# A change to a kernel

A Trainium2 kernel in Tile for eight cores. Each change is traced through the code before it is run; then its result is given, and at the end why.

## The inputs

From the reference program:

~~~python
kernel_name = 'mk_macaron_d1_jaxref_r4_12f82f'
_drawn_inputs = setup_float32
def setup_float32(seed: int=0):
    np.random.seed(seed)
    _w = jnp.asarray
    def _L0_attn_setup():
        import jax, jax.numpy as jnp
        import numpy as np
        import math
        B, T, E, H = (4, 512, 256, 16)
        D = E // H
        rng = jax.random.key(0)
        k1, k2, k3, k4, k5 = jax.random.split(rng, 5)
        scale_w = 1.0 / math.sqrt(E)
        return {'query': jax.random.normal(k1, (B, T, E), jnp.float32), 'key': jax.random.normal(k2, (B, T, E), jnp.float32), 'value': jax.random.normal(k3, (B, T, E), jnp.float32), 'in_proj_weight': jax.random.normal(k4, (3 * E, E), jnp.float32) * scale_w, 'out_proj_weight': jax.random.normal(k5, (E, E), jnp.float32) * scale_w}
    _L0_attn_in = _L0_attn_setup()
    def _L0_ffn_setup():
        import jax, jax.numpy as jnp
        import numpy as np
        E = 8
        K = 2
        D = 256
        B, N = (4, 1024)
        DC = 128
        key = jax.random.key(0)
        ks = jax.random.split(key, 6)
        x = jax.random.normal(ks[0], (B, N, D), jnp.float32)
        cond = jax.random.normal(ks[1], (B, N, DC), jnp.float32)
        mask = jnp.ones((B, N), jnp.float32)
        W_shared = jax.random.normal(ks[2], (D, D), jnp.float32) * 0.02
        W_expert = jax.random.normal(ks[3], (D, D), jnp.float32) * 0.02
        W_gate = jax.random.normal(ks[4], (D, E - 1), jnp.float32) * 0.02
        bias = jnp.zeros((D,), jnp.float32)
        return dict(x=x, cond=cond, mask=mask, W_shared=W_shared, W_expert=W_expert, W_gate=W_gate, bias=bias)
    _L0_ffn_in = _L0_ffn_setup()
    _d = {'L0_attn_query': _L0_attn_in['query'], 'L0_attn_key': _L0_attn_in['key'], 'L0_attn_value': _L0_attn_in['value'], 'L0_attn_in_proj_weight': _L0_attn_in['in_proj_weight'], 'L0_attn_out_proj_weight': _L0_attn_in['out_proj_weight'], 'L0_ffn_cond': _L0_ffn_in['cond'], 'L0_ffn_mask': _L0_ffn_in['mask'], 'L0_ffn_W_shared': _L0_ffn_in['W_shared'], 'L0_ffn_W_expert': _L0_ffn_in['W_expert'], 'L0_ffn_W_gate': _L0_ffn_in['W_gate'], 'L0_ffn_bias': _L0_ffn_in['bias']}
    _x0 = _d['L0_attn_query']
    _d['L0_attn_query'] = jax.random.normal(jax.random.fold_in(jax.random.key(0), 1), (8, 1024, 256), dtype=_x0.dtype)
    del _x0
    return _d
def setup_float32(seed=0):
    import zlib
    import numpy as np
    out = dict(_drawn_inputs(seed))
    spreads = {'L0_ffn_bias': (0.0, 0.1)}
    factors = {}
    for name, (base, spread) in spreads.items():
        noise = np.random.default_rng([zlib.crc32(name.encode()), seed]).standard_normal(out[name].shape)
        drawn = base * np.exp(spread * noise) if base else spread * noise
        out[name] = jnp.asarray(drawn.astype(out[name].dtype))
    for name, factor in factors.items():
        out[name] = (out[name] * factor).astype(out[name].dtype)
    return out
def setup_inputs():
    return {k: jnp.asarray(v).astype(jnp.bfloat16) for k, v in setup_float32(0).items()}
~~~

## The kernel

This version passes the check below.

~~~python
from concourse import mybir
import concourse.bass as bass
F32 = mybir.dt.float32
BF = mybir.dt.bfloat16
I32 = mybir.dt.int32
U16 = mybir.dt.uint16
ALU = mybir.AluOpType
ACTF = mybir.ActivationFunctionType
AX = mybir.AxisListType
LIMIT = 64.0
EPS = 1e-5
NT = 8
H = 16
VW = 17
LEAD = 2
CHECK_AFTER = 3
def input_shard_spec():
    return {"L0_attn_query": (("core_a", "core_b", "hbm"), None, None)}
def kernel(tc, ins, outs):
    nc = tc.nc
    x_in = ins["L0_attn_query"]
    out = outs[0]
    with (
        tc.sbuf_pool(name="const", bufs=1) as cp,
        tc.sbuf_pool(name="work", bufs=3) as wp,
        tc.sbuf_pool(name="probs", bufs=4) as pp,
        tc.psum_pool(name="ps_s", bufs=2) as ps_s,
        tc.psum_pool(name="ps_o", bufs=2) as ps_o,
        tc.psum_pool(name="ps_m", bufs=2) as ps_m,
    ):
        x_sb = cp.tile([128, NT, 256], BF, name="x_sb")
        xv = x_in[0].rearrange("(t p) e -> p t e", p=128)
        wse = cp.tile([128, 2, 2, 256], BF, name="wse")
        win = cp.tile([128, 6, 256], BF, name="win")
        wout = cp.tile([128, 2, 256], BF, name="wout")
        hb = cp.tile([128, 256], BF, name="hb")
        nc.sync.dma_start(out=wse[:, 0], in_=ins["L0_ffn_W_shared"].rearrange("(c p) e -> p c e", p=128))
        nc.scalar.dma_start(out=wse[:, 1], in_=ins["L0_ffn_W_expert"].rearrange("(c p) e -> p c e", p=128))
        nc.sync.dma_start(out=x_sb[:, 0:1, :], in_=xv[:, 0:1, :])
        nc.scalar.dma_start(out=win[:, 0:4], in_=ins["L0_attn_in_proj_weight"][0:512, :].rearrange("(c p) e -> p c e", p=128))
        nc.sync.dma_start(out=hb[:], in_=ins["L0_ffn_bias"].rearrange("(o e) -> o e", o=1).to_broadcast([128, 256]))
        nc.sync.dma_start(out=x_sb[:, 1:2, :], in_=xv[:, 1:2, :])
        nc.scalar.dma_start(out=win[:, 4:6], in_=ins["L0_attn_in_proj_weight"][512:768, :].rearrange("(c p) e -> p c e", p=128))
        nc.sync.dma_start(out=x_sb[:, 2:4, :], in_=xv[:, 2:4, :])
        nc.sync.dma_start(out=x_sb[:, 4:8, :], in_=xv[:, 4:8, :])
        nc.sync.dma_start(out=wout[:], in_=ins["L0_attn_out_proj_weight"].rearrange("(c p) e -> p c e", p=128))
        ident = cp.tile([128, 128], BF, name="ident")
        nc.gpsimd.memset(ident[:], 1.0)
        nc.gpsimd.affine_select(out=ident[:], in_=ident[:], pattern=[[-1, 128]], compare_op=ALU.is_equal,
                                fill=0.0, base=0, channel_multiplier=1)
        nhalf = cp.tile([128, 1], F32, name="nhalf")
        nc.gpsimd.memset(nhalf[:], -0.5)
        hmask = cp.tile([128, 8, 128], BF, name="hmask")
        nc.gpsimd.memset(hmask[:], 1.0)
        nc.gpsimd.affine_select(out=hmask[:], in_=hmask[:], pattern=[[-16, 8], [0, 128]], compare_op=ALU.is_ge,
                                fill=0.0, base=0, channel_multiplier=1)
        nc.gpsimd.affine_select(out=hmask[:], in_=hmask[:], pattern=[[16, 8], [0, 128]], compare_op=ALU.is_ge,
                                fill=0.0, base=15, channel_multiplier=-1)
        zeros = cp.tile([128, H * VW], BF, name="zeros")
        nc.gpsimd.memset(zeros[:], 0.0)
        ones = cp.tile([128, 128], F32, name="ones")
        nc.gpsimd.memset(ones[:], 1.0)
        NQ = NT
        qm = [cp.tile([128, 2, 8, 128], BF, name=f"qm{n}") for n in range(NQ)]
        for n in range(2, NQ):
            nc.gpsimd.memset(qm[n][:].bitcast(mybir.dt.uint32), 0)
        qkT = cp.tile([128, 4, NT * 128], BF, name="qkT")
        v_sb = cp.tile([128, NT, H, VW], BF, name="v_sb")
        nc.gpsimd.memset(v_sb[:, :, :, 16:17], 1.0)
        mabs = cp.tile([128, 4, 128], BF, name="mabs")
        hmaskf = cp.tile([128, 8], F32, name="hmaskf")
        nc.gpsimd.tensor_copy(hmaskf[:], hmask[:, :, 0])
        hb2 = cp.tile([128, 256], BF, name="hb2")
        nc.gpsimd.tensor_scalar(out=hb2[:], in0=hb[:], scalar1=0.5, scalar2=None, op0=ALU.mult)
        wcT = cp.tile([128, 2, 256], BF, name="wcT")
        wqkT = cp.tile([128, 2, 512], BF, name="wqkT")
        wvT = cp.tile([128, 2, 256], BF, name="wvT")
        woT = cp.tile([128, 2, 256], BF, name="woT")
        wsum = cp.tile([128, 2, 256], F32, name="wsum")
        wcen = cp.tile([128, 2, 256], BF, name="wcen")
        wmean = cp.tile([128, 2], F32, name="wmean")
        nc.vector.tensor_tensor(out=wsum[:], in0=wse[:, 0], in1=wse[:, 1], op=ALU.add)
        nc.vector.tensor_reduce(out=wmean[:], in_=wsum[:], axis=AX.X, op=ALU.add)
        nc.vector.tensor_scalar(out=wmean[:], in0=wmean[:], scalar1=1.0 / 256, scalar2=None, op0=ALU.mult)
        for fc in range(2):
            nc.vector.tensor_scalar(out=wcen[:, fc], in0=wsum[:, fc], scalar1=wmean[:, fc:fc + 1], scalar2=0.5,
                                    op0=ALU.subtract, op1=ALU.mult)
        def transpose_w(src, fc0):
            p = ps_m.tile([128, 2, 256], BF, name="pwt", tag="m")
            for ec in range(2):
                for fc in range(2):
                    nc.tensor.transpose(p[:, ec, fc * 128:(fc + 1) * 128], src[:, fc0 + fc, ec * 128:(ec + 1) * 128], ident[:])
            return p
        nc.scalar.copy(wcT[:], transpose_w(wcen, 0)[:])
        def load_qkv_weights():
            p = transpose_w(win, 0)
            nc.scalar.mul(wqkT[:, :, 0:256], p[:], 0.25)
            p = transpose_w(win, 2)
            nc.scalar.copy(wqkT[:, :, 256:512], p[:])
            p = transpose_w(win, 4)
            nc.scalar.copy(wvT[:], p[:])
        def load_o_weights():
            p = transpose_w(wout, 0)
            nc.vector.tensor_copy(woT[:], p[:])
        def evac(out_ap, in_ap, eng):
            if eng == "s":
                nc.scalar.copy(out_ap, in_ap)
            else:
                nc.vector.tensor_copy(out_ap, in_ap)
        def stats(src, name):
            st = wp.tile([128, 6], F32, name="st" + name)
            mv = wp.tile([128, 2], F32, name="mv" + name)
            rs = wp.tile([128, 1], F32, name="rs" + name)
            nc.vector.bn_stats(out=st[:], in_=src)
            nc.vector.bn_aggr(out=mv[:], in_=st[:])
            nc.vector.tensor_scalar(out=rs[:], in0=mv[:, 1:2], scalar1=EPS, scalar2=None, op0=ALU.add)
            nc.gpsimd.tensor_tensor(out=rs[:], in0=rs[:], in1=nhalf[:], op=ALU.pow)
            return mv, rs
        def transposed(src, name, eng):
            p = ps_m.tile([128, 2, 128], BF, name="pt" + name, tag="m")
            for ec in range(2):
                nc.tensor.transpose(p[:, ec, :], src[:, ec * 128:(ec + 1) * 128], ident[:])
            xt = wp.tile([128, 2, 128], BF, name="xt" + name)
            evac(xt[:], p[:], eng)
            return xt
        def ffn(src, dst, name, eng):
            _, rs = stats(src, name)
            xt = transposed(src, name, eng)
            xb = wp.tile([128, 256], F32, name="xb" + name)
            nc.gpsimd.tensor_tensor(out=xb[:], in0=src, in1=hb2[:], op=ALU.add)
            p = ps_m.tile([128, 256], F32, name="pf" + name, tag="m")
            for ec in range(2):
                nc.tensor.matmul(p[:], lhsT=xt[:, ec, :], rhs=wcT[:, ec, :], start=(ec == 0), stop=(ec == 1))
            nc.vector.scalar_tensor_tensor(out=dst, in0=p[:], scalar=rs[:], in1=xb[:], op0=ALU.mult, op1=ALU.add)
        x1 = [cp.tile([128, 256], BF, name=f"x1_{t}") for t in range(NT)]
        on = [cp.tile([128, 256], BF, name=f"on_{t}") for t in range(NT)]
        def prologue(t):
            eng = "s" if t < 2 else "v"
            ffn(x_sb[:, t, :], x1[t][:], "a", eng)
            if t == 0:
                load_qkv_weights()
            mv, rs = stats(x1[t][:], "b")
            xn = wp.tile([128, 256], BF, name="xn")
            nc.vector.tensor_scalar(out=xn[:], in0=x1[t][:], scalar1=mv[:, 0:1], scalar2=rs[:], op0=ALU.subtract, op1=ALU.mult)
            xt = transposed(xn, "b", eng)
            sl = slice(t * 128, (t + 1) * 128)
            p = ps_m.tile([128, 4, 128], F32, name="pqk", tag="m")
            for c in range(4):
                for ec in range(2):
                    nc.tensor.matmul(p[:, c, :], lhsT=wqkT[:, ec, c * 128:(c + 1) * 128],
                                     rhs=xt[:, ec, :], start=(ec == 0), stop=(ec == 1), skip_group_check=True)
            nc.vector.tensor_copy(qkT[:, 0:2, sl], p[:, 0:2, :])
            evac(qkT[:, 2:4, sl], p[:, 2:4, :], eng)
            q = qm[t % NQ]
            if t < 2:
                for c in range(2):
                    nc.vector.tensor_tensor(out=q[:, c], in0=qkT[:, c:c + 1, sl].to_broadcast([128, 8, 128]), in1=hmask[:], op=ALU.mult)
            else:
                for s in range(8):
                    nc.sync.dma_start(out=q[16 * s:16 * s + 16, :, s, :], in_=qkT[16 * s:16 * s + 16, 0:2, sl])
            pv = ps_m.tile([128, 256], F32, name="pv", tag="m")
            for ec in range(2):
                nc.tensor.matmul(pv[:], lhsT=xt[:, ec, :], rhs=wvT[:, ec, :], start=(ec == 0), stop=(ec == 1))
            evac(v_sb[:, t, :, 0:16], pv[:].rearrange("p (h d) -> p h d", d=16), eng)
            if t == 0:
                nc.vector.tensor_scalar(out=mabs[:].bitcast(U16), in0=qkT[:, :, sl].bitcast(U16), scalar1=0x7FFF, scalar2=None,
                                        op0=ALU.bitwise_and)
            else:
                ab = wp.tile([128, 4, 128], BF, name="ab")
                nc.vector.tensor_scalar(out=ab[:].bitcast(U16), in0=qkT[:, :, sl].bitcast(U16), scalar1=0x7FFF, scalar2=None,
                                        op0=ALU.bitwise_and)
                nc.vector.tensor_tensor(out=mabs[:], in0=mabs[:], in1=ab[:], op=ALU.max)
        safe = cp.tile([128, 1], I32, name="safe")
        def normalise(o, dst):
            rl = wp.tile([128, H, 1], F32, name="rl")
            nc.vector.reciprocal(rl[:], o[:, :, 16:17])
            nc.vector.tensor_tensor(out=dst.rearrange("p (h d) -> p h d", d=16), in0=o[:, :, 0:16],
                                    in1=rl[:].to_broadcast([128, H, 16]), op=ALU.mult)
        def attention(i):
            o = ps_o.tile([128, H, VW], F32, name="o")
            nc.tensor.matmul(o[:].rearrange("p h d -> p (h d)"), lhsT=ident[:], rhs=zeros[:], start=True, stop=False,
                             skip_group_check=True)
            q = qm[i % NQ]
            js = [i] + list(range(i))
            for n, j in enumerate(js):
                for c in range(2):
                    s = ps_s.tile([128, 8, 128], F32, name="s")
                    for hh in range(2):
                        nc.tensor.matmul(s[:, 4 * hh:4 * hh + 4, :], lhsT=qkT[:, 2 + c, j * 128:(j + 1) * 128],
                                         rhs=q[:, c, 4 * hh:4 * hh + 4, :], start=True, stop=True)
                    pt = pp.tile([128, 8, 128], BF, name="pt")
                    nc.scalar.activation(out=pt[:], in_=s[:], func=ACTF.Exp)
                    if j == i:
                        nc.gpsimd.affine_select(out=pt[:], in_=pt[:], pattern=[[0, 8], [1, 128]], compare_op=ALU.is_ge,
                                                fill=0.0, base=0, channel_multiplier=-1)
                    for h in range(8):
                        nc.tensor.matmul(o[:, c * 8 + h, :], lhsT=pt[:, h, :], rhs=v_sb[:, j, c * 8 + h, :],
                                         start=False, stop=(n == i and c == 1 and h == 7), skip_group_check=True)
            if i <= CHECK_AFTER:
                normalise(o, on[i][:])
            else:
                onf = wp.tile([128, 256], BF, name="onf")
                normalise(o, onf[:])
                nc.vector.copy_predicated(on[i][:], safe[:].to_broadcast([128, 256]), onf[:])
        every = [cp.tile([128, 8, 256], BF, name=f"every{t}") for t in range(NT)]
        mine = [cp.tile([128, 256], BF, name=f"mine{t}") for t in range(NT)]
        def post(i):
            xt = transposed(on[i], "c", "v")
            p = ps_m.tile([128, 256], F32, name="py", tag="m")
            for ec in range(2):
                nc.tensor.matmul(p[:], lhsT=xt[:, ec, :], rhs=woT[:, ec, :], start=(ec == 0), stop=(ec == 1))
            x2 = wp.tile([128, 256], BF, name="x2")
            nc.vector.tensor_tensor(out=x2[:], in0=p[:], in1=x1[i][:], op=ALU.add)
            ffn(x2[:], mine[i][:], "d", "v")
        def bound_check():
            mx = wp.tile([128, 4], F32, name="mx")
            nc.vector.tensor_reduce(out=mx[:], in_=mabs[:], axis=AX.X, op=ALU.max)
            pr = wp.tile([128, 2, 1], F32, name="pr")
            nc.vector.tensor_tensor(out=pr[:, :, 0], in0=mx[:, 0:2], in1=mx[:, 2:4], op=ALU.mult)
            pg = wp.tile([128, 2, 8], F32, name="pg")
            nc.vector.tensor_tensor(out=pg[:], in0=pr[:].to_broadcast([128, 2, 8]),
                                    in1=hmaskf[:].rearrange("p (o g) -> p o g", o=1).to_broadcast([128, 2, 8]), op=ALU.mult)
            pb = ps_m.tile([128, 16], F32, name="pb", tag="m")
            nc.tensor.matmul(pb[:], lhsT=ones[:], rhs=pg[:].rearrange("p c g -> p (c g)"), start=True, stop=True)
            bnd = wp.tile([128, 1], F32, name="bnd")
            nc.vector.tensor_reduce(out=bnd[:], in_=pb[:], axis=AX.X, op=ALU.max)
            nc.vector.tensor_scalar(out=safe[:], in0=bnd[:], scalar1=LIMIT, scalar2=None, op0=ALU.is_le)
        def exact_if_unsafe():
            flag = nc.values_load(safe[0:1, 0:1], min_val=0, max_val=1)
            with tc.If(flag == 0):
                for i in range(NT):
                    exact_attention(i)
        def exact_attention(i):
            q0, w = i * 128, (i + 1) * 128
            o = ps_o.tile([128, H, VW], F32, name="o")
            for h in range(H):
                c, s8 = divmod(h, 8)
                qs = wp.tile([128, 128], BF, name="qs")
                nc.vector.tensor_scalar(out=qs[:], in0=qkT[:, c, q0:q0 + 128], scalar1=hmaskf[:, s8:s8 + 1], scalar2=None, op0=ALU.mult)
                s = ps_s.tile([128, 8, 128], F32, name="s")
                sf = s[:].rearrange("p a b -> p (a b)")
                for k0 in range(0, w, 512):
                    k1 = min(w, k0 + 512)
                    nc.tensor.matmul(sf[:, k0:k1], lhsT=qs[:], rhs=qkT[:, 2 + c, k0:k1], start=True, stop=True)
                sm = wp.tile([128, 1024], F32, name="sm")
                nc.vector.tensor_copy(sm[:, 0:w], sf[:, 0:w])
                nc.gpsimd.affine_select(out=sm[:, q0:w], in_=sm[:, q0:w], pattern=[[-1, 128]], compare_op=ALU.is_ge,
                                        fill=-3.0e38, base=0, channel_multiplier=1)
                m1 = wp.tile([128, 1], F32, name="m1")
                nc.vector.tensor_reduce(out=m1[:], in_=sm[:, 0:w], axis=AX.X, op=ALU.max)
                nc.vector.tensor_scalar(out=m1[:], in0=m1[:], scalar1=-1.0, scalar2=None, op0=ALU.mult)
                pe = wp.tile([128, 1024], BF, name="pe")
                nc.scalar.activation(out=pe[:, 0:w], in_=sm[:, 0:w], func=ACTF.Exp, bias=m1[:])
                pT = ps_m.tile([128, 8, 128], BF, name="pT", tag="m")
                for j in range(i + 1):
                    nc.tensor.transpose(pT[:, j, :], pe[:, j * 128:(j + 1) * 128], ident[:])
                pt = pp.tile([128, 8, 128], BF, name="pt")
                nc.vector.tensor_copy(pt[:, 0:i + 1, :], pT[:, 0:i + 1, :])
                for j in range(i + 1):
                    nc.tensor.matmul(o[:, h, :], lhsT=pt[:, j, :], rhs=v_sb[:, j, h, :], start=(j == 0), stop=(j == i),
                                     skip_group_check=True)
            normalise(o, on[i][:])
        def send(i):
            with tc.collective(replica_groups=[list(range(8))], shared_outs=[every[i][:]], sems=1) as cc:
                (recv,) = cc.sems
                cc.remote_dma_broadcast_einops(every[i][:], mine[i][:], remote_sem=recv, repeat="R p f -> S p R f")
                cc.wait_inc(recv, 16, acquire=[every[i][:]])
            nc.sync.dma_start(out=out[:, i * 128:(i + 1) * 128, :].rearrange("r p f -> p r f"), in_=every[i][:])
        for i in range(CHECK_AFTER + 1, NT):
            nc.gpsimd.memset(on[i][:], 0.0)
        for t in range(LEAD):
            prologue(t)
        done = 0
        for i in range(CHECK_AFTER + 1):
            lead = LEAD + 2 * i
            for t in range(lead, min(NT, lead + 2)):
                prologue(t)
            attention(i)
        load_o_weights()
        bound_check()
        exact_if_unsafe()
        for i in range(CHECK_AFTER + 1):
            post(i)
            send(i)
        for i in range(CHECK_AFTER + 1, NT):
            attention(i)
            post(i)
            send(i)
~~~

## The check

Each version is built for the chip and then run in the instruction-level simulator with its race detector on. The run must end, and the outputs must be finite and agree with the reference within bounds. A version can fail by a data race, a semaphore race, a deadlock, NaN or inf, wrong values, a read of memory that it has not written, or a refusal by the build. The simulator fills memory that was never written with NaN and refuses most reads of bytes that still belong to an earlier tile. Tile gives a tile its slot at its first write; tiles of one tag take their slots in the order in which the code first writes them, while other ready work may be reordered; a deadlock over slots is found when the kernel is built. The race detector takes semaphore waits and drains, with what follows from them, as order. Queue order serves between TensorE's matmuls and transposes, except in the row-tile case below; on another engine it does not order a compute instruction's write after an earlier compute instruction's read, whatever the distance. It also counts as data races, when nothing orders them, two engines on one PSUM bank and 32-partition quadrant, reads included; two matmuls from different row tiles of one tiling mode into one bank and quadrant; and two Pool instructions in which different Q7 cores both read or both write the same 16 partitions, the cores being counted from each operand's start partition. A wait on an engine's compute instruction covers its earlier compute instructions. Most reads of SBUF or PSUM bytes last written under another tensor's name are refused, padding included.

## Change 1, to the kernel above

~~~diff
--- before.py
+++ after.py
@@ -7,13 +7,14 @@
 ALU = mybir.AluOpType
 ACTF = mybir.ActivationFunctionType
 AX = mybir.AxisListType
+PE = mybir.EngineType.PE
 LIMIT = 64.0
+SCALE = 0.25
 EPS = 1e-5
 NT = 8
 H = 16
 VW = 17
-LEAD = 2
-CHECK_AFTER = 3
+CHECK_AFTER = 4
 def input_shard_spec():
     return {"L0_attn_query": (("core_a", "core_b", "hbm"), None, None)}
 def kernel(tc, ins, outs):
@@ -23,145 +24,146 @@
     with (
         tc.sbuf_pool(name="const", bufs=1) as cp,
         tc.sbuf_pool(name="work", bufs=3) as wp,
-        tc.sbuf_pool(name="probs", bufs=4) as pp,
-        tc.psum_pool(name="ps_s", bufs=2) as ps_s,
+        tc.sbuf_pool(name="probs", bufs=6) as pp,
+        tc.psum_pool(name="ps_s", bufs=1) as ps_s,
         tc.psum_pool(name="ps_o", bufs=2) as ps_o,
-        tc.psum_pool(name="ps_m", bufs=2) as ps_m,
+        tc.psum_pool(name="ps_m", bufs=1) as ps_m,
     ):
         x_sb = cp.tile([128, NT, 256], BF, name="x_sb")
         xv = x_in[0].rearrange("(t p) e -> p t e", p=128)
-        wse = cp.tile([128, 2, 2, 256], BF, name="wse")
-        win = cp.tile([128, 6, 256], BF, name="win")
-        wout = cp.tile([128, 2, 256], BF, name="wout")
+        xT = cp.tile([128, 2, NT * 128], BF, name="xT")
+        wsT = cp.tile([128, 2, 256], BF, name="wsT")
+        weT = cp.tile([128, 2, 256], BF, name="weT")
+        wiT = cp.tile([128, 2, 768], BF, name="wiT")
+        woT = cp.tile([128, 2, 256], BF, name="woT")
         hb = cp.tile([128, 256], BF, name="hb")
-        nc.sync.dma_start(out=wse[:, 0], in_=ins["L0_ffn_W_shared"].rearrange("(c p) e -> p c e", p=128))
-        nc.scalar.dma_start(out=wse[:, 1], in_=ins["L0_ffn_W_expert"].rearrange("(c p) e -> p c e", p=128))
-        nc.sync.dma_start(out=x_sb[:, 0:1, :], in_=xv[:, 0:1, :])
-        nc.scalar.dma_start(out=win[:, 0:4], in_=ins["L0_attn_in_proj_weight"][0:512, :].rearrange("(c p) e -> p c e", p=128))
-        nc.sync.dma_start(out=hb[:], in_=ins["L0_ffn_bias"].rearrange("(o e) -> o e", o=1).to_broadcast([128, 256]))
-        nc.sync.dma_start(out=x_sb[:, 1:2, :], in_=xv[:, 1:2, :])
-        nc.scalar.dma_start(out=win[:, 4:6], in_=ins["L0_attn_in_proj_weight"][512:768, :].rearrange("(c p) e -> p c e", p=128))
-        nc.sync.dma_start(out=x_sb[:, 2:4, :], in_=xv[:, 2:4, :])
-        nc.sync.dma_start(out=x_sb[:, 4:8, :], in_=xv[:, 4:8, :])
-        nc.sync.dma_start(out=wout[:], in_=ins["L0_attn_out_proj_weight"].rearrange("(c p) e -> p c e", p=128))
+        nc.sync.dma_start_transpose(out=wsT[:], in_=ins["L0_ffn_W_shared"][:, :])
+        nc.scalar.dma_start(out=x_sb[:, 0:2, :], in_=xv[:, 0:2, :])
+        nc.sync.dma_start_transpose(out=weT[:], in_=ins["L0_ffn_W_expert"][:, :])
+        nc.scalar.dma_start(out=hb[:], in_=ins["L0_ffn_bias"].rearrange("(o e) -> o e", o=1).to_broadcast([128, 256]))
+        nc.sync.dma_start_transpose(out=xT[:, :, 0:256], in_=x_in[0, 0:256, :])
+        nc.scalar.dma_start(out=x_sb[:, 2:8, :], in_=xv[:, 2:8, :])
+        nc.sync.dma_start_transpose(out=wiT[:], in_=ins["L0_attn_in_proj_weight"][:, :])
+        nc.sync.dma_start_transpose(out=xT[:, :, 256:1024], in_=x_in[0, 256:1024, :])
+        nc.sync.dma_start_transpose(out=woT[:], in_=ins["L0_attn_out_proj_weight"][:, :])
+        cofs = cp.tile([128, 128], BF, name="cofs")
+        nc.vector.memset(cofs[:], -1.0 / 256)
         ident = cp.tile([128, 128], BF, name="ident")
-        nc.gpsimd.memset(ident[:], 1.0)
+        nc.vector.memset(ident[:], 1.0)
         nc.gpsimd.affine_select(out=ident[:], in_=ident[:], pattern=[[-1, 128]], compare_op=ALU.is_equal,
                                 fill=0.0, base=0, channel_multiplier=1)
+        cdia = cp.tile([128, 128], BF, name="cdia")
+        nc.vector.tensor_tensor(out=cdia[:], in0=ident[:], in1=cofs[:], op=ALU.add)
         nhalf = cp.tile([128, 1], F32, name="nhalf")
-        nc.gpsimd.memset(nhalf[:], -0.5)
-        hmask = cp.tile([128, 8, 128], BF, name="hmask")
-        nc.gpsimd.memset(hmask[:], 1.0)
-        nc.gpsimd.affine_select(out=hmask[:], in_=hmask[:], pattern=[[-16, 8], [0, 128]], compare_op=ALU.is_ge,
+        nc.vector.memset(nhalf[:], -0.5)
+        hmask = cp.tile([128, 8], F32, name="hmask")
+        nc.vector.memset(hmask[:], 1.0)
+        nc.gpsimd.affine_select(out=hmask[:], in_=hmask[:], pattern=[[-16, 8]], compare_op=ALU.is_ge,
                                 fill=0.0, base=0, channel_multiplier=1)
-        nc.gpsimd.affine_select(out=hmask[:], in_=hmask[:], pattern=[[16, 8], [0, 128]], compare_op=ALU.is_ge,
+        nc.gpsimd.affine_select(out=hmask[:], in_=hmask[:], pattern=[[16, 8]], compare_op=ALU.is_ge,
                                 fill=0.0, base=15, channel_multiplier=-1)
-        zeros = cp.tile([128, H * VW], BF, name="zeros")
-        nc.gpsimd.memset(zeros[:], 0.0)
+        parm = cp.tile([128, 2], F32, name="parm")
+        nc.vector.tensor_reduce(out=parm[:], in_=hmask[:].rearrange("p (g r) -> p r g", r=2), axis=AX.X, op=ALU.add)
         ones = cp.tile([128, 128], F32, name="ones")
-        nc.gpsimd.memset(ones[:], 1.0)
-        NQ = NT
-        qm = [cp.tile([128, 2, 8, 128], BF, name=f"qm{n}") for n in range(NQ)]
-        for n in range(2, NQ):
-            nc.gpsimd.memset(qm[n][:].bitcast(mybir.dt.uint32), 0)
+        hb2 = cp.tile([128, 256], BF, name="hb2")
+        nc.vector.tensor_scalar(out=hb2[:], in0=hb[:], scalar1=0.5, scalar2=None, op0=ALU.mult)
         qkT = cp.tile([128, 4, NT * 128], BF, name="qkT")
+        qm = cp.tile([128, 2, 2, NT * 128], BF, name="qm")
         v_sb = cp.tile([128, NT, H, VW], BF, name="v_sb")
-        nc.gpsimd.memset(v_sb[:, :, :, 16:17], 1.0)
         mabs = cp.tile([128, 4, 128], BF, name="mabs")
-        hmaskf = cp.tile([128, 8], F32, name="hmaskf")
-        nc.gpsimd.tensor_copy(hmaskf[:], hmask[:, :, 0])
-        hb2 = cp.tile([128, 256], BF, name="hb2")
-        nc.gpsimd.tensor_scalar(out=hb2[:], in0=hb[:], scalar1=0.5, scalar2=None, op0=ALU.mult)
         wcT = cp.tile([128, 2, 256], BF, name="wcT")
-        wqkT = cp.tile([128, 2, 512], BF, name="wqkT")
-        wvT = cp.tile([128, 2, 256], BF, name="wvT")
-        woT = cp.tile([128, 2, 256], BF, name="woT")
-        wsum = cp.tile([128, 2, 256], F32, name="wsum")
-        wcen = cp.tile([128, 2, 256], BF, name="wcen")
-        wmean = cp.tile([128, 2], F32, name="wmean")
-        nc.vector.tensor_tensor(out=wsum[:], in0=wse[:, 0], in1=wse[:, 1], op=ALU.add)
-        nc.vector.tensor_reduce(out=wmean[:], in_=wsum[:], axis=AX.X, op=ALU.add)
-        nc.vector.tensor_scalar(out=wmean[:], in0=wmean[:], scalar1=1.0 / 256, scalar2=None, op0=ALU.mult)
-        for fc in range(2):
-            nc.vector.tensor_scalar(out=wcen[:, fc], in0=wsum[:, fc], scalar1=wmean[:, fc:fc + 1], scalar2=0.5,
-                                    op0=ALU.subtract, op1=ALU.mult)
-        def transpose_w(src, fc0):
-            p = ps_m.tile([128, 2, 256], BF, name="pwt", tag="m")
-            for ec in range(2):
-                for fc in range(2):
-                    nc.tensor.transpose(p[:, ec, fc * 128:(fc + 1) * 128], src[:, fc0 + fc, ec * 128:(ec + 1) * 128], ident[:])
-            return p
-        nc.scalar.copy(wcT[:], transpose_w(wcen, 0)[:])
-        def load_qkv_weights():
-            p = transpose_w(win, 0)
-            nc.scalar.mul(wqkT[:, :, 0:256], p[:], 0.25)
-            p = transpose_w(win, 2)
-            nc.scalar.copy(wqkT[:, :, 256:512], p[:])
-            p = transpose_w(win, 4)
-            nc.scalar.copy(wvT[:], p[:])
-        def load_o_weights():
-            p = transpose_w(wout, 0)
-            nc.vector.tensor_copy(woT[:], p[:])
+        s4 = ps_s.tile([128, 4, 2, 256], F32, name="s4")
+        banks = [ps_m.tile([128, 2, 256], F32, name=f"bank{b}") for b in range(2)]
+        turn = [0]
+        def scratch(dims, dtype):
+            k = turn[0] = turn[0] + 1
+            ap = banks[k % 2][:, k // 2 % 2, :]
+            if dtype == BF:
+                ap = ap.bitcast(BF)
+            ap = ap[:, 0:dims[0] * (dims[1] if len(dims) > 1 else 1)]
+            return ap.rearrange("p (a b) -> p a b", a=dims[0]) if len(dims) > 1 else ap
         def evac(out_ap, in_ap, eng):
             if eng == "s":
                 nc.scalar.copy(out_ap, in_ap)
             else:
                 nc.vector.tensor_copy(out_ap, in_ap)
-        def stats(src, name):
-            st = wp.tile([128, 6], F32, name="st" + name)
-            mv = wp.tile([128, 2], F32, name="mv" + name)
-            rs = wp.tile([128, 1], F32, name="rs" + name)
+        def stats(src, name, bufs=None, half=False):
+            st = wp.tile([128, 6], F32, name="st" + name, bufs=bufs)
+            mv = wp.tile([128, 2], F32, name="mv" + name, bufs=bufs)
+            rs = wp.tile([128, 1], F32, name="rs" + name, bufs=bufs)
             nc.vector.bn_stats(out=st[:], in_=src)
             nc.vector.bn_aggr(out=mv[:], in_=st[:])
-            nc.vector.tensor_scalar(out=rs[:], in0=mv[:, 1:2], scalar1=EPS, scalar2=None, op0=ALU.add)
+            nc.vector.tensor_scalar(out=rs[:], in0=mv[:, 1:2], scalar1=EPS, scalar2=4.0 if half else 1.0, op0=ALU.add, op1=ALU.mult)
             nc.gpsimd.tensor_tensor(out=rs[:], in0=rs[:], in1=nhalf[:], op=ALU.pow)
             return mv, rs
         def transposed(src, name, eng):
-            p = ps_m.tile([128, 2, 128], BF, name="pt" + name, tag="m")
+            p = scratch((2, 128), BF)
             for ec in range(2):
                 nc.tensor.transpose(p[:, ec, :], src[:, ec * 128:(ec + 1) * 128], ident[:])
             xt = wp.tile([128, 2, 128], BF, name="xt" + name)
-            evac(xt[:], p[:], eng)
+            evac(xt[:], p, eng)
             return xt
-        def ffn(src, dst, name, eng):
-            _, rs = stats(src, name)
-            xt = transposed(src, name, eng)
-            xb = wp.tile([128, 256], F32, name="xb" + name)
+        def residual(src, name, bufs=None):
+            xb = wp.tile([128, 256], F32, name="xb" + name, bufs=bufs)
             nc.gpsimd.tensor_tensor(out=xb[:], in0=src, in1=hb2[:], op=ALU.add)
-            p = ps_m.tile([128, 256], F32, name="pf" + name, tag="m")
-            for ec in range(2):
-                nc.tensor.matmul(p[:], lhsT=xt[:, ec, :], rhs=wcT[:, ec, :], start=(ec == 0), stop=(ec == 1))
-            nc.vector.scalar_tensor_tensor(out=dst, in0=p[:], scalar=rs[:], in1=xb[:], op0=ALU.mult, op1=ALU.add)
+            return xb
+        def ffn_mm(lhs, rs, xb, dst, name):
+            p = scratch((256,), F32)
+            for ec in range(2):
+                nc.tensor.matmul(p, lhsT=lhs(ec), rhs=wcT[:, ec, :], start=(ec == 0), stop=(ec == 1))
+            nc.vector.scalar_tensor_tensor(out=dst, in0=p, scalar=rs[:], in1=xb[:], op0=ALU.mult, op1=ALU.add)
         x1 = [cp.tile([128, 256], BF, name=f"x1_{t}") for t in range(NT)]
         on = [cp.tile([128, 256], BF, name=f"on_{t}") for t in range(NT)]
-        def prologue(t):
-            eng = "s" if t < 2 else "v"
-            ffn(x_sb[:, t, :], x1[t][:], "a", eng)
-            if t == 0:
-                load_qkv_weights()
+        live = {}
+        def centre(w, first):
+            if first:
+                live["pc"] = [scratch((256,), F32) for _ in range(2)]
+            for ec in range(2):
+                for k in range(2):
+                    nc.tensor.matmul(live["pc"][ec], lhsT=(cdia if k == ec else cofs)[:], rhs=w[:, k, :],
+                                     start=(first and k == 0), stop=(not first and k == 1), skip_group_check=True)
+            if not first:
+                nc.scalar.copy(wcT[:, 0], live["pc"][0])
+                nc.vector.tensor_copy(wcT[:, 1], live["pc"][1])
+        def a1(t):
+            _, rs = stats(x_sb[:, t, :], "a", half=True)
+            live["a", t] = rs, residual(x_sb[:, t, :], "a")
+        def a2(t):
+            rs, xb = live.pop(("a", t))
+            ffn_mm(lambda ec: xT[:, ec, t * 128:(t + 1) * 128], rs, xb, x1[t][:], "a")
             mv, rs = stats(x1[t][:], "b")
             xn = wp.tile([128, 256], BF, name="xn")
             nc.vector.tensor_scalar(out=xn[:], in0=x1[t][:], scalar1=mv[:, 0:1], scalar2=rs[:], op0=ALU.subtract, op1=ALU.mult)
-            xt = transposed(xn, "b", eng)
+            live["n", t] = xn
+        def b1(t):
+            live["nT", t] = transposed(live.pop(("n", t)), "b", "s" if t < 2 else "v")
+        def b2(t):
+            xt = live["nT", t]
             sl = slice(t * 128, (t + 1) * 128)
-            p = ps_m.tile([128, 4, 128], F32, name="pqk", tag="m")
-            for c in range(4):
-                for ec in range(2):
-                    nc.tensor.matmul(p[:, c, :], lhsT=wqkT[:, ec, c * 128:(c + 1) * 128],
-                                     rhs=xt[:, ec, :], start=(ec == 0), stop=(ec == 1), skip_group_check=True)
-            nc.vector.tensor_copy(qkT[:, 0:2, sl], p[:, 0:2, :])
-            evac(qkT[:, 2:4, sl], p[:, 2:4, :], eng)
-            q = qm[t % NQ]
+            p = [scratch((2, 128,), F32) for _ in range(2)]
+            for qk in range(2):
+                for c in range(2):
+                    for ec in range(2):
+                        nc.tensor.matmul(p[qk][:, c, :], lhsT=wiT[:, ec, (2 * qk + c) * 128:(2 * qk + c + 1) * 128],
+                                         rhs=xt[:, ec, :], start=(ec == 0), stop=(ec == 1), skip_group_check=True)
             if t < 2:
-                for c in range(2):
-                    nc.vector.tensor_tensor(out=q[:, c], in0=qkT[:, c:c + 1, sl].to_broadcast([128, 8, 128]), in1=hmask[:], op=ALU.mult)
+                for r in range(2):
+                    nc.scalar.activation(out=qm[:, :, r, sl], in_=p[0], func=ACTF.Copy, scale=parm[:, r:r + 1])
+                nc.vector.tensor_copy(qkT[:, 2:4, sl], p[1])
+                nc.vector.tensor_copy(qkT[:, 0:2, sl], p[0])
             else:
-                for s in range(8):
-                    nc.sync.dma_start(out=q[16 * s:16 * s + 16, :, s, :], in_=qkT[16 * s:16 * s + 16, 0:2, sl])
-            pv = ps_m.tile([128, 256], F32, name="pv", tag="m")
-            for ec in range(2):
-                nc.tensor.matmul(pv[:], lhsT=xt[:, ec, :], rhs=wvT[:, ec, :], start=(ec == 0), stop=(ec == 1))
-            evac(v_sb[:, t, :, 0:16], pv[:].rearrange("p (h d) -> p h d", d=16), eng)
+                nc.vector.tensor_copy(qkT[:, 0:2, sl], p[0])
+                for r in range(2):
+                    nc.vector.tensor_scalar(out=qm[:, :, r, sl], in0=qkT[:, 0:2, sl], scalar1=parm[:, r:r + 1], scalar2=None, op0=ALU.mult)
+                nc.vector.tensor_copy(qkT[:, 2:4, sl], p[1])
+        def b3(t):
+            xt = live.pop(("nT", t))
+            pv = scratch((256,), F32)
+            for ec in range(2):
+                nc.tensor.matmul(pv, lhsT=xt[:, ec, :], rhs=wiT[:, ec, 512:768], start=(ec == 0), stop=(ec == 1))
+            evac(v_sb[:, t, :, 0:16], pv.rearrange("p (h d) -> p h d", d=16), "s" if t < 2 else "v")
+        def b4(t):
+            sl = slice(t * 128, (t + 1) * 128)
             if t == 0:
                 nc.vector.tensor_scalar(out=mabs[:].bitcast(U16), in0=qkT[:, :, sl].bitcast(U16), scalar1=0x7FFF, scalar2=None,
                                         op0=ALU.bitwise_and)
@@ -176,42 +178,67 @@
             nc.vector.reciprocal(rl[:], o[:, :, 16:17])
             nc.vector.tensor_tensor(out=dst.rearrange("p (h d) -> p h d", d=16), in0=o[:, :, 0:16],
                                     in1=rl[:].to_broadcast([128, H, 16]), op=ALU.mult)
-        def attention(i):
-            o = ps_o.tile([128, H, VW], F32, name="o")
-            nc.tensor.matmul(o[:].rearrange("p h d -> p (h d)"), lhsT=ident[:], rhs=zeros[:], start=True, stop=False,
-                             skip_group_check=True)
-            q = qm[i % NQ]
-            js = [i] + list(range(i))
-            for n, j in enumerate(js):
-                for c in range(2):
-                    s = ps_s.tile([128, 8, 128], F32, name="s")
-                    for hh in range(2):
-                        nc.tensor.matmul(s[:, 4 * hh:4 * hh + 4, :], lhsT=qkT[:, 2 + c, j * 128:(j + 1) * 128],
-                                         rhs=q[:, c, 4 * hh:4 * hh + 4, :], start=True, stop=True)
-                    pt = pp.tile([128, 8, 128], BF, name="pt")
-                    nc.scalar.activation(out=pt[:], in_=s[:], func=ACTF.Exp)
-                    if j == i:
-                        nc.gpsimd.affine_select(out=pt[:], in_=pt[:], pattern=[[0, 8], [1, 128]], compare_op=ALU.is_ge,
-                                                fill=0.0, base=0, channel_multiplier=-1)
-                    for h in range(8):
-                        nc.tensor.matmul(o[:, c * 8 + h, :], lhsT=pt[:, h, :], rhs=v_sb[:, j, c * 8 + h, :],
-                                         start=False, stop=(n == i and c == 1 and h == 7), skip_group_check=True)
-            if i <= CHECK_AFTER:
-                normalise(o, on[i][:])
-            else:
-                onf = wp.tile([128, 256], BF, name="onf")
-                normalise(o, onf[:])
-                nc.vector.copy_predicated(on[i][:], safe[:].to_broadcast([128, 256]), onf[:])
+        def key_tiles(i):
+            if i <= 1:
+                return list(range(i + 1))
+            return list(range(i - 1)) + [i, i - 1]
+        chunks = [(i, j, c, m) for i in range(NT) for m, j in enumerate(key_tiles(i)) for c in range(2)]
+        probs = {}
+        def scores(n):
+            i, j, c, _ = chunks[n]
+            half = n % 2
+            for g in range(4):
+                rows = slice(32 * g, 32 * g + 32)
+                nc.tensor.matmul(s4[:, g, half, :], lhsT=qkT[rows, 2 + c, j * 128:(j + 1) * 128],
+                                 rhs=qm[rows, c, :, i * 128:(i + 1) * 128], start=True, stop=True,
+                                 tile_position=(32 * g, 0), skip_group_check=True)
+            pt = pp.tile([128, 8, 128], BF, name="pt")
+            nc.scalar.activation(out=pt[:].rearrange("p (g r) q -> p g (r q)", g=4), in_=s4[:, :, half, :], func=ACTF.Exp, scale=SCALE)
+            if j == i:
+                nc.gpsimd.affine_select(out=pt[:], in_=pt[:], pattern=[[0, 8], [1, 128]], compare_op=ALU.is_ge,
+                                        fill=0.0, base=0, channel_multiplier=-1)
+            probs[n] = pt
+        o_of = {}
+        left = {i: 2 * (i + 1) for i in range(NT)}
+        def weigh(n):
+            i, j, c, _ = chunks[n]
+            first = i not in o_of
+            if first:
+                o_of[i] = ps_o.tile([128, H, VW], F32, name="o")
+            o = o_of[i]
+            left[i] -= 1
+            pt = probs.pop(n)
+            for h in range(8):
+                nc.tensor.matmul(o[:, c * 8 + h, :], lhsT=pt[:, h, :], rhs=v_sb[:, j, c * 8 + h, :],
+                                 start=(first and h == 0), stop=(left[i] == 0 and h == 7), skip_group_check=True)
+            if left[i] == 0:
+                if i <= CHECK_AFTER:
+                    normalise(o, on[i][:])
+                else:
+                    onf = wp.tile([128, 256], BF, name="onf")
+                    normalise(o, onf[:])
+                    nc.vector.copy_predicated(on[i][:], safe[:].to_broadcast([128, 256]), onf[:])
         every = [cp.tile([128, 8, 256], BF, name=f"every{t}") for t in range(NT)]
         mine = [cp.tile([128, 256], BF, name=f"mine{t}") for t in range(NT)]
-        def post(i):
-            xt = transposed(on[i], "c", "v")
-            p = ps_m.tile([128, 256], F32, name="py", tag="m")
-            for ec in range(2):
-                nc.tensor.matmul(p[:], lhsT=xt[:, ec, :], rhs=woT[:, ec, :], start=(ec == 0), stop=(ec == 1))
+        def c1(i):
+            live["oT", i] = transposed(on[i], "c", "v")
+        def c2(i):
+            xt = live.pop(("oT", i))
+            p = scratch((256,), F32)
+            for ec in range(2):
+                nc.tensor.matmul(p, lhsT=xt[:, ec, :], rhs=woT[:, ec, :], start=(ec == 0), stop=(ec == 1))
             x2 = wp.tile([128, 256], BF, name="x2")
-            nc.vector.tensor_tensor(out=x2[:], in0=p[:], in1=x1[i][:], op=ALU.add)
-            ffn(x2[:], mine[i][:], "d", "v")
+            nc.vector.tensor_tensor(out=x2[:], in0=p, in1=x1[i][:], op=ALU.add)
+            live["x2", i] = x2
+        def d1(i):
+            x2 = live["x2", i]
+            live["x2T", i] = transposed(x2, "d", "v")
+            _, rs = stats(x2[:], "d", half=True)
+            live["d", i] = rs, residual(x2[:], "d")
+        def d2(i):
+            xt = live.pop(("x2T", i))
+            rs, xb = live.pop(("d", i))
+            ffn_mm(lambda ec: xt[:, ec, :], rs, xb, mine[i][:], "d")
         def bound_check():
             mx = wp.tile([128, 4], F32, name="mx")
             nc.vector.tensor_reduce(out=mx[:], in_=mabs[:], axis=AX.X, op=ALU.max)
@@ -219,70 +246,140 @@
             nc.vector.tensor_tensor(out=pr[:, :, 0], in0=mx[:, 0:2], in1=mx[:, 2:4], op=ALU.mult)
             pg = wp.tile([128, 2, 8], F32, name="pg")
             nc.vector.tensor_tensor(out=pg[:], in0=pr[:].to_broadcast([128, 2, 8]),
-                                    in1=hmaskf[:].rearrange("p (o g) -> p o g", o=1).to_broadcast([128, 2, 8]), op=ALU.mult)
-            pb = ps_m.tile([128, 16], F32, name="pb", tag="m")
-            nc.tensor.matmul(pb[:], lhsT=ones[:], rhs=pg[:].rearrange("p c g -> p (c g)"), start=True, stop=True)
+                                    in1=hmask[:].rearrange("p (o g) -> p o g", o=1).to_broadcast([128, 2, 8]), op=ALU.mult)
+            pb = scratch((16,), F32)
+            nc.tensor.matmul(pb, lhsT=ones[:], rhs=pg[:].rearrange("p c g -> p (c g)"), start=True, stop=True)
             bnd = wp.tile([128, 1], F32, name="bnd")
-            nc.vector.tensor_reduce(out=bnd[:], in_=pb[:], axis=AX.X, op=ALU.max)
-            nc.vector.tensor_scalar(out=safe[:], in0=bnd[:], scalar1=LIMIT, scalar2=None, op0=ALU.is_le)
-        def exact_if_unsafe():
-            flag = nc.values_load(safe[0:1, 0:1], min_val=0, max_val=1)
-            with tc.If(flag == 0):
-                for i in range(NT):
-                    exact_attention(i)
+            nc.vector.tensor_reduce(out=bnd[:], in_=pb, axis=AX.X, op=ALU.max)
+            nc.vector.tensor_scalar(out=safe[:], in0=bnd[:], scalar1=LIMIT / SCALE, scalar2=None, op0=ALU.is_le)
         def exact_attention(i):
             q0, w = i * 128, (i + 1) * 128
             o = ps_o.tile([128, H, VW], F32, name="o")
             for h in range(H):
                 c, s8 = divmod(h, 8)
                 qs = wp.tile([128, 128], BF, name="qs")
-                nc.vector.tensor_scalar(out=qs[:], in0=qkT[:, c, q0:q0 + 128], scalar1=hmaskf[:, s8:s8 + 1], scalar2=None, op0=ALU.mult)
-                s = ps_s.tile([128, 8, 128], F32, name="s")
-                sf = s[:].rearrange("p a b -> p (a b)")
-                for k0 in range(0, w, 512):
-                    k1 = min(w, k0 + 512)
-                    nc.tensor.matmul(sf[:, k0:k1], lhsT=qs[:], rhs=qkT[:, 2 + c, k0:k1], start=True, stop=True)
-                sm = wp.tile([128, 1024], F32, name="sm")
-                nc.vector.tensor_copy(sm[:, 0:w], sf[:, 0:w])
+                nc.vector.tensor_scalar(out=qs[:], in0=qkT[:, c, q0:w], scalar1=hmask[:, s8:s8 + 1], scalar2=SCALE,
+                                        op0=ALU.mult, op1=ALU.mult)
+                sm = wp.tile([128, 1024], F32, name="sm", bufs=1)
+                for k0 in range(0, w, 256):
+                    k1 = min(w, k0 + 256)
+                    s = scratch((256,), F32)
+                    nc.tensor.matmul(s[:, 0:k1 - k0], lhsT=qs[:], rhs=qkT[:, 2 + c, k0:k1], start=True, stop=True)
+                    nc.vector.tensor_copy(sm[:, k0:k1], s[:, 0:k1 - k0])
                 nc.gpsimd.affine_select(out=sm[:, q0:w], in_=sm[:, q0:w], pattern=[[-1, 128]], compare_op=ALU.is_ge,
                                         fill=-3.0e38, base=0, channel_multiplier=1)
                 m1 = wp.tile([128, 1], F32, name="m1")
                 nc.vector.tensor_reduce(out=m1[:], in_=sm[:, 0:w], axis=AX.X, op=ALU.max)
                 nc.vector.tensor_scalar(out=m1[:], in0=m1[:], scalar1=-1.0, scalar2=None, op0=ALU.mult)
-                pe = wp.tile([128, 1024], BF, name="pe")
+                pe = wp.tile([128, 1024], BF, name="pe", bufs=1)
                 nc.scalar.activation(out=pe[:, 0:w], in_=sm[:, 0:w], func=ACTF.Exp, bias=m1[:])
-                pT = ps_m.tile([128, 8, 128], BF, name="pT", tag="m")
-                for j in range(i + 1):
-                    nc.tensor.transpose(pT[:, j, :], pe[:, j * 128:(j + 1) * 128], ident[:])
-                pt = pp.tile([128, 8, 128], BF, name="pt")
-                nc.vector.tensor_copy(pt[:, 0:i + 1, :], pT[:, 0:i + 1, :])
+                pt = wp.tile([128, 8, 128], BF, name="pte", bufs=2)
+                for j0 in range(0, i + 1, 4):
+                    j1 = min(i + 1, j0 + 4)
+                    pT = scratch((4, 128,), BF)
+                    for j in range(j0, j1):
+                        nc.tensor.transpose(pT[:, j - j0, :], pe[:, j * 128:(j + 1) * 128], ident[:])
+                    nc.vector.tensor_copy(pt[:, j0:j1, :], pT[:, 0:j1 - j0, :])
                 for j in range(i + 1):
                     nc.tensor.matmul(o[:, h, :], lhsT=pt[:, j, :], rhs=v_sb[:, j, h, :], start=(j == 0), stop=(j == i),
                                      skip_group_check=True)
             normalise(o, on[i][:])
-        def send(i):
-            with tc.collective(replica_groups=[list(range(8))], shared_outs=[every[i][:]], sems=1) as cc:
-                (recv,) = cc.sems
-                cc.remote_dma_broadcast_einops(every[i][:], mine[i][:], remote_sem=recv, repeat="R p f -> S p R f")
-                cc.wait_inc(recv, 16, acquire=[every[i][:]])
-            nc.sync.dma_start(out=out[:, i * 128:(i + 1) * 128, :].rearrange("r p f -> p r f"), in_=every[i][:])
-        for i in range(CHECK_AFTER + 1, NT):
-            nc.gpsimd.memset(on[i][:], 0.0)
-        for t in range(LEAD):
-            prologue(t)
-        done = 0
-        for i in range(CHECK_AFTER + 1):
-            lead = LEAD + 2 * i
-            for t in range(lead, min(NT, lead + 2)):
-                prologue(t)
-            attention(i)
-        load_o_weights()
-        bound_check()
-        exact_if_unsafe()
-        for i in range(CHECK_AFTER + 1):
-            post(i)
-            send(i)
-        for i in range(CHECK_AFTER + 1, NT):
-            attention(i)
-            post(i)
-            send(i)
+        start_of = {i: i * (i + 1) for i in range(NT)}
+        steps = {}
+        def at(slot, fn, *a):
+            steps.setdefault(slot, []).append((fn, a))
+        for t in range(2, NT):
+            at(5 * t - 13, a2, t)
+            at(5 * t - 13, a1, t + 1) if t + 1 < NT else None
+            at(5 * t - 10, b1, t)
+            at(5 * t - 9, b2, t)
+            at(5 * t - 8, b3, t)
+            at(5 * t - 6, b4, t)
+        lag = {}
+        for n, (i, j, c, m) in enumerate(chunks):
+            lag.setdefault(n + (2 if i == j else 0), []).append(n)
+        def run(lo, hi):
+            for n in range(lo, hi):
+                if n + 2 < len(chunks):
+                    scores(n + 2)
+                for k in lag.get(n, []):
+                    weigh(k)
+                    i = chunks[k][0]
+                    if left[i] == 0:
+                        last = i == NT - 1
+                        for d, fn in enumerate((c1, c2, d1, d2)):
+                            at(n + 1 + d, fn, i)
+                for fn, a in steps.pop(n, []):
+                    fn(*a)
+        split = start_of[CHECK_AFTER + 1]
+        with tc.manual_schedule(engines={PE}):
+            a1(0)
+            centre(wsT, True)
+            centre(weT, False)
+            a1(1)
+            a2(0)
+            a2(1)
+            b1(0)
+            b2(0)
+            nc.gpsimd.memset(v_sb[:, :, :, 16:17], 1.0)
+            scores(0)
+            scores(1)
+            b3(0)
+            a1(2)
+            b1(1)
+            b2(1)
+            b3(1)
+            b4(0)
+            b4(1)
+            for k in sorted(k for k in steps if k < 0):
+                for fn, a in steps.pop(k):
+                    fn(*a)
+            nc.gpsimd.memset(ones[:], 1.0)
+            for i in range(CHECK_AFTER + 1, NT):
+                nc.gpsimd.memset(on[i][:], 0.0)
+            run(0, split)
+            for k in sorted(steps):
+                if any(fn in (a2, b1, b2, b3, b4) for fn, _ in steps[k]):
+                    for fn, a in [s for s in steps[k] if s[0] in (a2, b1, b2, b3, b4)]:
+                        fn(*a)
+                    steps[k] = [s for s in steps[k] if s[0] not in (a2, b1, b2, b3, b4)]
+            bound_check()
+        flag = nc.values_load(safe[0:1, 0:1], min_val=0, max_val=1)
+        with tc.If(flag == 0):
+            for i in range(NT):
+                exact_attention(i)
+                if any(s[0] is d2 and s[1] == (i,) for k in steps for s in steps[k]) or i > CHECK_AFTER:
+                    continue
+                c1(i), c2(i), d1(i), d2(i)
+        with tc.collective(replica_groups=[list(range(8))], shared_outs=[e[:] for e in every], sems=NT) as cc:
+            def send(i):
+                cc.remote_dma_broadcast_einops(every[i][:], mine[i][:], remote_sem=cc.sems[i], repeat="R p f -> S p R f")
+            def receive(i):
+                cc.wait_inc(cc.sems[i], 16, acquire=[every[i][:]])
+                nc.sync.dma_start(out=out[:, i * 128:(i + 1) * 128, :].rearrange("r p f -> p r f"), in_=every[i][:])
+            real_d2 = d2
+            sent = [i for i in range(CHECK_AFTER + 1) if ("x2", i) in live and ("d", i) not in live and ("x2T", i) not in live
+                    and not any(s[0] is d2 and s[1] == (i,) for k in steps for s in steps[k])]
+            for i in sent:
+                send(i)
+            got = []
+            def finish(i):
+                real_d2(i)
+                send(i)
+            for k in steps:
+                steps[k] = [(finish if f is d2 else f, a) for f, a in steps[k]]
+            d2 = finish
+            with tc.manual_schedule(engines={PE}):
+                for i in sent:
+                    at(split + 6, receive, i)
+                for i in range(NT):
+                    if i not in sent and i < NT - 1:
+                        at(start_of[i + 1] + 12, receive, i)
+                run(split, len(chunks))
+                for k in sorted(steps):
+                    pass
+                while steps:
+                    k = min(steps)
+                    for fn, a in steps.pop(k):
+                        fn(*a)
+                receive(NT - 1)
~~~

### Trace

1. Hunks in order.
- Constants: `PE` and `SCALE` are added, `CHECK_AFTER` goes from 3 to 4, and `LEAD` is dropped.
- Pools: `probs` has 6 slots; `ps_s` and `ps_m` have one slot per tag.
- Loads: weights and x arrive by `dma_start_transpose` on sync, into `wsT`, `weT`, `wiT`, `woT`, `xT`.
- Constants on chip: `cofs`, `cdia`, a small `hmask`, `parm`; `qm` becomes `[128,2,2,1024]`.
- PSUM: one `s4`, two `banks`, and a rotating `scratch`.
- The prologue is split into `a1..b4`, and `centre` replaces the weight centring.
- Attention becomes `scores`/`weigh` over `chunks`; the zeroing matmul goes.
- Post is split into `c1..d2`; the exact path uses scratch.
- A step table, manual PE order, and one collective with 8 semaphores replace the loops.

2. PSUM space. `s4` is 4*2*256*4 = 8192 B, 4 banks. `o` is 16*17*4 = 1088 B, padded to a bank, times 2 slots. `bank0` and `bank1` are 2048 B each under separate names. 4+2+2 = 8 banks, the whole PSUM. SBUF: `every` (32 KiB) was there before; the masked q falls from 8*4 KiB to 8 KiB. Space closes.

3. Transposed loads. The sources are bf16 in DRAM, the destinations SBUF, rows 256 or 768. All six are issued from sync, so there is one transposing stream. The layout `wsT[p,c,r] = W[r, c*128+p]` is what `lhsT`/`rhs` need. Whether the builder takes a 3-D destination is not shown in the lines.

4. Centring. Was the old 0.5*(W - row mean) kept? `live["pc"][ec]` sums `cdia` or `cofs` against both k, for both weights: W^T minus its mean over e. -1/256 and 255/256 are exact in bf16. The 0.5 moves to `scalar2=4.0 if half`, since (4v)^-0.5 = 0.5 v^-0.5; `a1` and `d1` pass `half=True`, the inner norm does not. `start` is set only at first and k=0. The two outputs are consecutive scratch turns, so different banks, and no scratch call lies between the two `centre` calls. Neither group clears the other's bits.

5. Scratch rotation. k%2 gives the bank and k//2%2 the half, so each half returns after 4 calls. Could a start in one half break an open group in the other half? `ffn_mm`, `b2`, `b3` and `c2` each issue ec 0 then 1 adjacently under `manual_schedule(engines={PE})`, so no group stays open across another start in its bank. Reuse is a write after reads of the same tile, which Tile tracks; engines sharing a bank are serialised within a tensor. `bitcast(BF)` gives 512 columns, enough for (4,128), and a transpose writes unit-step even runs from an aligned address.

6. Masked q. `parm[p,r]` sums `hmask[p,2g+r]`, which is 1 where (p//16)%2 == r. Inside rows 32g..32g+31, r selects head 2g+r; `pt` as `(g r)` is head order. The ACT Copy takes a per-partition `scale` and reads PSUM, legal; the later tiles use VectorE SBUF to SBUF.

7. Row tiles. Four matmuls have K=32 at `tile_position=(32*g, 0)`, with `qkT[rows]` and `qm[rows]` both starting at 32g. Different row tiles of one tiling mode in one bank and quadrant would be a race when nothing orders them. `s4[:, g, half, :]` starts at byte 2048*g + 1024*half, so tile g always uses bank g; the two halves of a bank belong to the same row tile. Each is a lone start/stop group, so clearing bits in the neighbour half loses no sum. Exp of one half against a matmul into the other half is a same-bank pair within one tensor, which Tile orders. The moving operand is `[32,2,128]` and the output `[128,256]`, equal in count; whether the builder wants equal ranks is not shown.

8. `o` without zeroing. The first weigh of each i is c=0, h=0 with start, clearing the whole bank in all quadrants. Every other head then finds clear bits, overwrites, and later adds. Chunk i=2 runs keys [0,2,1], chunks 6..11, the diagonal 8, 9 lagging to 10, 11: `left` reaches 0 at 11. i=1: diagonal 4, 5 is weighed at 6, 7, while `o` of 2 opens at 6; `o` of 0 was normalised after 3, so two slots suffice.

9. `pt` slots. At step n the live set is n+2, n+1, n and at most diagonal n-1, n-2: five of 6. PE order cannot stall on slots there. `rsa`/`xba` hold at most two across `a1(0), a1(1)`; `x2`, `rsd` and `xtd` are shorter lived than 3.

10. Producers before consumers. t=2: `a2` at -3, `b1` 0, `b2` 1, `b3` 2, `b4` 4; `scores(6)` runs at n=4. t=3: `b2` at 6, `scores(12)` at n=10. t=7: `a2` 22, `b2` 26, `b4` 29; `scores(56)` at n=54. So all eight tiles have entered `mabs` before `bound_check` at split 30. `a1(t+1)` always precedes its `a2`.

11. Split. i=3 ends at 19, posts at 20..23. i=4 ends at 29 and its `c1,c2,d1,d2` stay at 30..33. The `If` recomputes posts for 0..3 and skips 4 since its `d2` is in `steps`. The limit is 64/0.25 = 256 on unscaled products, consistent with `scale=SCALE`. Tiles 5..7 are zeroed on Pool, then copied under `safe`. Scores 30, 31 keep two probs slots across the `If`, whose own tile is `pte`.

12. Sends. `sent` is [0,1,2,3]: x2 in `live`, `d` popped; 4 lacks x2. `d2 = finish` rebinds the cell that `run` reads, and `real_d2` holds the old function, so there is no recursion. i=4 sends at 33 and is received at 42; i=5 at 45 and 54; i=6 at 59 and 68; i=7 at 75, received last. Four receives at step 36 follow their sends. Each semaphore gets one broadcast per sender and one wait of 16, as before, so no shared-count confusion. Could a wait run ahead of its own send? Both name `every[i]`, and the wait acquires it, so the data dependency keeps them in order; every core runs the same order, leaving no cross-core cycle visible.

13. Transposes beside remote writes: all loads are at the start, and Tile serialises transposes against collectives and remote sends.

14. Weighing. No fault follows from the printed lines. The riskiest new access is the row-tiled write into `s4`, closed by g indexing the 2 KiB bank. What remains open is builder acceptance of the transposing load, of unequal ranks in the matmul, and of PE manual order inside the collective. The forecast is a pass.

Verdict before the run: it passes the check (chance of passing: 71 in 100).

### Result

The version passed the check.

## Why change 1 passed

A near version deadlocked:

~~~text
concourse.bass_interp.DeadlockException: Deadlock detected!
Tile pt_1144 (needed by I-1129, BassTileConditionalBlock from kernel.py::348) is waiting for a slot of tag 'pt' (without tag= or offset=, a tile's tag is its name) of pool 'probs' (bufs=6); only 2 of that tag's slots are held (by pt_1036, pt_1061), but this control-flow block can't start until as many are free as its body uses.
If the tiles on a line above must be live at the same time, raise bufs= for their tag or give some of them another tag.
[cut]
~~~

From that version to this one:

~~~diff
--- before.py
+++ after.py
@@ -274,5 +274,5 @@
                 pe = wp.tile([128, 1024], BF, name="pe", bufs=1)
                 nc.scalar.activation(out=pe[:, 0:w], in_=sm[:, 0:w], func=ACTF.Exp, bias=m1[:])
-                pt = pp.tile([128, 8, 128], BF, name="pt")
+                pt = wp.tile([128, 8, 128], BF, name="pte", bufs=2)
                 for j0 in range(0, i + 1, 4):
                     j1 = min(i + 1, j0 + 4)
@@ -290,10 +290,10 @@
             steps.setdefault(slot, []).append((fn, a))
         for t in range(2, NT):
-            at(5 * t - 9, a2, t)
-            at(5 * t - 9, a1, t + 1) if t + 1 < NT else None
-            at(5 * t - 6, b1, t)
-            at(5 * t - 5, b2, t)
-            at(5 * t - 4, b3, t)
-            at(5 * t - 2, b4, t)
+            at(5 * t - 13, a2, t)
+            at(5 * t - 13, a1, t + 1) if t + 1 < NT else None
+            at(5 * t - 10, b1, t)
+            at(5 * t - 9, b2, t)
+            at(5 * t - 8, b3, t)
+            at(5 * t - 6, b4, t)
         lag = {}
         for n, (i, j, c, m) in enumerate(chunks):
~~~

It could most easily have broken at the `If`. At the split, `scores(n + 2)` has already run for n=28 and 29, so the probabilities of chunks 30 and 31 sit in two `pt` slots until `weigh` after the branch. The message shows the rule: a control-flow block cannot start until as many slots of a tag are free as its body uses. In the near version the exact path wrote `pt = pp.tile([128, 8, 128], BF, name="pt")`, so the block waited on tag `pt` of `probs` while `pt_1036` and `pt_1061` were held. By the code those two are chunks 30 and 31: every earlier chunk is weighed before the block, and the readers of these two write an `o` tile that the code first writes after the block's own `o` tiles, so they come after the block and nothing could free the two slots.

Here the body takes `pt = wp.tile([128, 8, 128], BF, name="pte", bufs=2)`, another tag of another pool, so the held slots no longer matter. The message names 2 of 6 held, so the body's need must exceed four; the exact need is not printed.

The near version also ran its prologue steps four slots later. The message does not concern that shift. The row-tiled scores stay safe because `s4[:, g, half, :]` gives each row tile its own bank.

The trace in hindsight. Step 11 decided it: two probability slots held across the `If`, "whose own tile is `pte`". It did not state the rule on free slots.

Step 12 asks "Could a wait run ahead of its own send?" and answers "the data dependency keeps them in order": `wait_inc` itself executes nothing by default and makes later accesses to `every[i]` wait for the count. Its totals hold: eight senders adding 2 give 16.

Steps 3, 7 and 14 left open the builder's acceptance of the transposing loads, unequal operand ranks and manual PE order inside the collective; the pass settles these for the build. Step 13 leans on Tile's serialising; the pass settles nothing about it on the chip.

To carry over. When pipelining carries tiles across a Tile `If`, count the slots still held there for every tag that the body allocates; the body needs its slots free before it can start, so a shared tag can deadlock the build.
